# A change to a kernel

A Trainium2 kernel in Tile. Each change is traced through the code before it is run; then its result is given, and at the end why.

## The inputs

From the reference program:

~~~python
kernel_name = 'mk_seq_preln_d1_jaxref_r4_85541d'
_drawn_inputs = setup_inputs
def setup_inputs(seed: int=0):
    np.random.seed(seed)
    _w = jnp.asarray
    def _L0_attn_setup():
        import jax, jax.numpy as jnp
        import numpy as np
        B, T, D, H = (64, 128, 256, 256)
        key = jax.random.key(seed)
        k1, k2, k3 = jax.random.split(key, 3)
        scale = 0.02
        return {'x': jax.random.normal(k1, (B, T, D), dtype=jnp.float32), 'Wi': jax.random.normal(k2, (H, D), dtype=jnp.float32) * scale, 'bi': jnp.zeros((H,), dtype=jnp.float32), 'Wh': jax.random.normal(k3, (H, H), dtype=jnp.float32) * scale, 'bh': jnp.zeros((H,), dtype=jnp.float32)}
    _L0_attn_in = _L0_attn_setup()
    def _L0_ffn_setup():
        import jax, jax.numpy as jnp
        import numpy as np
        B, T, D = (4, 512, 256)
        H, DH, E, SEL = (8, 64, 5, 2)
        def _topk_mask(logits, k):
            _, idx = jax.lax.top_k(logits, k)
            return jnp.sum(jax.nn.one_hot(idx, logits.shape[-1], dtype=logits.dtype), axis=-2)
        key = jax.random.key(seed)
        ks = jax.random.split(key, 7)
        s = 0.02
        x = jax.random.normal(ks[0], (B, T, D), dtype=jnp.float32)
        Wq = jax.random.normal(ks[1], (D, H * DH), dtype=jnp.float32) * s
        Wk = jax.random.normal(ks[2], (D, H * DH), dtype=jnp.float32) * s
        Ws = jax.random.normal(ks[3], (D, H * E), dtype=jnp.float32) * s
        Wd = jax.random.normal(ks[4], (D, H * E), dtype=jnp.float32) * s
        Wv = jax.random.normal(ks[5], (E, D, DH), dtype=jnp.float32) * s
        Wo = jax.random.normal(ks[6], (E, DH, D), dtype=jnp.float32) * s
        return {'x': x, 'Wq': Wq, 'Wk': Wk, 'Ws': Ws, 'Wd': Wd, 'Wv': Wv, 'Wo': Wo}
    _L0_ffn_in = _L0_ffn_setup()
    _d = {'L0_attn_x': _L0_attn_in['x'], 'L0_attn_Wi': _L0_attn_in['Wi'], 'L0_attn_bi': _L0_attn_in['bi'], 'L0_attn_Wh': _L0_attn_in['Wh'], 'L0_attn_bh': _L0_attn_in['bh'], 'L0_ffn_Wq': _L0_ffn_in['Wq'], 'L0_ffn_Wk': _L0_ffn_in['Wk'], 'L0_ffn_Ws': _L0_ffn_in['Ws'], 'L0_ffn_Wd': _L0_ffn_in['Wd'], 'L0_ffn_Wv': _L0_ffn_in['Wv'], 'L0_ffn_Wo': _L0_ffn_in['Wo']}
    _x0 = _d['L0_attn_x']
    _d['L0_attn_x'] = jax.random.normal(jax.random.fold_in(jax.random.key(seed), 1), (2, 2048, 256), dtype=_x0.dtype)
    del _x0
    return _d
def setup_inputs(seed=0):
    import zlib
    import numpy as np
    out = dict(_drawn_inputs(seed))
    spreads = {'L0_attn_bi': (0.0, 0.1), 'L0_attn_bh': (0.0, 0.1)}
    factors = {'L0_ffn_Wq': 8.0,
     'L0_ffn_Wk': 8.0,
     'L0_ffn_Ws': 7.448,
     'L0_ffn_Wd': 5.795,
     'L0_ffn_Wv': 2.752,
     'L0_ffn_Wo': 2.773}
    for name, (base, spread) in spreads.items():
        noise = np.random.default_rng([zlib.crc32(name.encode()), seed]).standard_normal(out[name].shape)
        drawn = base * np.exp(spread * noise) if base else spread * noise
        out[name] = jnp.asarray(drawn.astype(out[name].dtype))
    for name, factor in factors.items():
        out[name] = (out[name] * factor).astype(out[name].dtype)
    return out
~~~

## The kernel

This version passes the check below.

~~~python
from contextlib import ExitStack
import concourse.bass as bass
import concourse.tile as tile
from concourse import mybir
from concourse.masks import make_identity
from concourse._compat import with_exitstack
F32 = mybir.dt.float32
I32 = mybir.dt.int32
AF = mybir.ActivationFunctionType
ALU = mybir.AluOpType
AX = mybir.AxisListType
P = 128
EPS = 1e-5
PSUM = bass.MemoryType.PSUM
@with_exitstack
def rnn_then_switchhead_kernel(
    ctx: ExitStack,
    tc: tile.TileContext,
    x: bass.AP,
    WiT: bass.AP,
    bi: bass.AP,
    WhT: bass.AP,
    bh: bass.AP,
    Wq: bass.AP,
    Wk: bass.AP,
    Ws: bass.AP,
    Wd: bass.AP,
    Wv: bass.AP,
    Wo: bass.AP,
    out: bass.AP,
):
    nc = tc.nc
    B, T, D = x.shape
    E, _, DH = Wv.shape
    H = Wq.shape[1] // DH
    KC = D // P
    NCH = T // P
    NP = H // 2
    QB = 512
    NQ = T // QB
    QS = QB // P
    ED = E * DH
    HE = H * E
    SCALE = float(DH) ** -0.5
    const = ctx.enter_context(tc.tile_pool(name="const", bufs=1))
    keep = ctx.enter_context(tc.tile_pool(name="keep", bufs=1))
    early = ctx.enter_context(tc.tile_pool(name="early", bufs=1))
    rw = ctx.enter_context(ExitStack())
    rconst = rw.enter_context(tc.tile_pool(name="rconst", bufs=1))
    xt = []
    for c in range(NCH):
        t = rconst.tile([P, B, D], F32, tag=f"x{c}", name=f"x{c}")
        xt.append(t)
    dram = ctx.enter_context(tc.tile_pool(name="dram", bufs=1, space=bass.MemoryType.DRAM))
    x1d = dram.tile([NCH, P, B, D], F32, name="x1d")
    yd = dram.tile([B, T // 512, P, 4, E, DH], F32, name="yd")
    xvd = dram.tile([B, NCH // 4, P, 4, DH, E], F32, name="xvd")
    def load_x(c):
        nc.sync.dma_start(
            out=xt[c], in_=x.rearrange("b (n s) d -> s n b d", s=NCH)[c]
        )
    load_x(0)
    wi = rconst.tile([P, KC, D], F32, name="wi")
    wh = rconst.tile([P, KC, D], F32, name="wh")
    bias = rconst.tile([P, 2, KC], F32, name="bias")
    bsum = rconst.tile([P, KC], F32, name="bsum")
    nc.scalar.dma_start(out=wi, in_=WiT.rearrange("(c p) h -> p c h", p=P))
    nc.scalar.dma_start(out=wh, in_=WhT.rearrange("(c p) h -> p c h", p=P))
    with nc.allow_non_contiguous_dma(reason="two columns of biases"):
        nc.scalar.dma_start(out=bias[:, 0, :], in_=bi.rearrange("(c p) -> p c", p=P))
        nc.scalar.dma_start(out=bias[:, 1, :], in_=bh.rearrange("(c p) -> p c", p=P))
    ident = const.tile([P, P], F32, name="ident")
    make_identity(nc, ident)
    for c in range(1, NCH):
        load_x(c)
    wsd = const.tile([P, KC, 2 * HE], F32, name="wsd")
    nc.scalar.dma_start(out=wsd[:, :, 0:HE], in_=Ws.rearrange("(c p) g -> p c g", p=P))
    nc.scalar.dma_start(out=wsd[:, :, HE:], in_=Wd.rearrange("(c p) g -> p c g", p=P))
    wq = const.tile([P, KC, H * DH], F32, name="wq")
    wk = const.tile([P, KC, H * DH], F32, name="wk")
    wv = const.tile([P, KC, E, DH], F32, name="wv")
    wo = const.tile([P, (ED + P - 1) // P, D], F32, name="wo")
    nc.sync.dma_start(out=wq, in_=Wq.rearrange("(c p) h -> p c h", p=P))
    nc.sync.dma_start(out=wk, in_=Wk.rearrange("(c p) h -> p c h", p=P))
    for kc in range(KC):
        nc.sync.dma_start(
            out=wv[:, kc], in_=Wv[:, kc * P : (kc + 1) * P, :].rearrange("e p k -> p e k")
        )
    wo_rows = Wo.rearrange("e k d -> (e k) d")
    o_chunks = [(i, min(P, ED - i)) for i in range(0, ED, P)]
    nc.vector.memset(wo[:, len(o_chunks) - 1, :], 0.0)
    for i, (r0, n) in enumerate(o_chunks):
        nc.sync.dma_start(out=wo[0:n, i, :], in_=wo_rows[r0 : r0 + n, :])
    ones32 = const.tile([P, 32], F32, name="ones32")
    nc.vector.memset(ones32, 1.0)
    ramp = const.tile([P, E], F32, name="ramp")
    for e in range(E):
        nc.vector.memset(ramp[:, e : e + 1], float(e))
    xn2T = keep.tile([P, KC, B, T], F32, name="xn2T")
    gates_all = keep.tile([P, NCH, B, 2 * HE], F32, name="gates_all")
    ps_m = ctx.enter_context(tc.tile_pool(name="ps_m", bufs=2, space=PSUM))
    def misc(shape, nm):
        return ps_m.tile(shape, F32, tag="m", name=nm)
    heads = [(b, h) for b in range(B) for h in range(H)]
    HC = NCH // 2
    k_of, q_of = {}, {}
    def keys(i, part):
        b, h = heads[i]
        if part == 0:
            k_of[i] = early.tile([P, HC, P], F32, tag="k", bufs=2, name=f"k{i}")
        pk = misc([P, HC // 2, P], f"pk{i}_{part}")
        c0 = part * HC
        xc = xn2T[:, :, b, :].rearrange("p k (c o n) -> p k c o n", o=2, n=P)
        for kc in range(KC):
            for o in range(2):
                for g in range(0, DH, 32):
                    at_col = o * DH + g
                    nc.tensor.matmul(
                        pk[at_col : at_col + 32],
                        lhsT=wk[:, kc, h * DH + g : h * DH + g + 32],
                        rhs=xc[:, kc, c0 // 2 : (c0 + HC) // 2, o, :],
                        start=kc == 0,
                        stop=kc == KC - 1,
                        tile_position=(0, at_col),
                    )
        nc.scalar.copy(k_of[i][:, c0 // 2 : (c0 + HC) // 2, :], pk)
    def queries(i, part):
        b, h = heads[i]
        pq = misc([P, QB], f"pq{i}_{part}")
        for kc in range(KC):
            for o in range(2):
                n = 2 * part + o
                for g in range(0, DH, 32):
                    at_col = o * DH + g
                    nc.tensor.matmul(
                        pq[at_col : at_col + 32, :],
                        lhsT=wq[:, kc, h * DH + g : h * DH + g + 32],
                        rhs=xn2T[:, kc, b, n * QB : (n + 1) * QB],
                        start=kc == 0,
                        stop=kc == KC - 1,
                        tile_position=(0, at_col),
                    )
        q = early.tile([P, QB], F32, tag="q", bufs=2, name=f"q{i}_{part}")
        qs = early.tile([P, QB], F32, tag="qs", bufs=2, name=f"qs{i}_{part}")
        nc.scalar.mul(q, pq, SCALE)
        nc.sync.dma_start(out=qs[0:DH, :], in_=q[DH:P, :])
        nc.sync.dma_start(out=qs[DH:P, :], in_=q[0:DH, :])
        q_of[i, 2 * part] = (q, qs)
        q_of[i, 2 * part + 1] = (qs, q)
    def stats(pool, mv, src, nm):
        st = pool.tile([P, 6], F32, tag="ln_st", name=f"st{nm}")
        nc.vector.bn_stats(st, src)
        nc.vector.bn_aggr(mv, st)
    def guess(pool, mv, n, nm):
        neg = pool.tile([P, n], F32, tag=f"ln_m{n}", name=f"m{nm}")
        nc.vector.tensor_scalar(neg, mv[:, :, 0], -1.0, None, ALU.mult)
        v = pool.tile([P, n], F32, tag=f"ln_v{n}", name=f"v{nm}")
        nc.vector.tensor_scalar(v, mv[:, :, 1], EPS, None, ALU.add)
        half = pool.tile([P, n], I32, tag=f"ln_i{n}", name=f"i{nm}")
        nc.vector.tensor_scalar(half, v.bitcast(I32), 1, None, ALU.logical_shift_right)
        y = pool.tile([P, n], I32, tag=f"ln_y{n}", name=f"y{nm}")
        nc.vector.tensor_scalar(y, half, -1.0, float(0x5F3759DF), ALU.mult, ALU.add)
        return neg, v, y.bitcast(F32)
    def newton(pool, v, y, n, steps, nm):
        for k in steps:
            a = pool.tile([P, n], F32, tag=f"ln_a{n}", name=f"a{nm}_{k}")
            nc.vector.scalar_tensor_tensor(a, y, -0.5, y, ALU.mult, ALU.mult)
            h = pool.tile([P, n], F32, tag=f"ln_h{n}", name=f"h{nm}_{k}")
            nc.vector.tensor_tensor(h, a, v, ALU.mult)
            z = pool.tile([P, n], F32, tag=f"ln_z{n}", name=f"z{nm}_{k}")
            nc.vector.scalar_tensor_tensor(z, h, 1.5, y, ALU.add, ALU.mult)
            y = z
        return y
    def scales(pool, mv, n, nm):
        neg, v, y = guess(pool, mv, n, nm)
        return neg, newton(pool, v, y, n, range(3), nm)
    def normalize(dst, src, neg, y, k, eng=nc.gpsimd):
        eng.tensor_scalar(
            dst, src, neg[:, k : k + 1], y[:, k : k + 1], ALU.add, ALU.mult
        )
    def choose(pool, b, c0, n, half, nm, logits):
        gl = gates_all[:, c0 : c0 + n, b, half * HE : (half + 1) * HE]
        g = gl.rearrange("p c (h e) -> p c h e", e=E)
        nc.scalar.copy(logits, gl)
        g0 = logits.rearrange("p c (h e) -> p c h e", e=E)
        rank = pool.tile([P, n, H, E], F32, tag="rank", bufs=1, name=f"rank{nm}")
        nc.gpsimd.tensor_copy(
            rank.rearrange("p c h e -> p (c h) e"),
            ramp.unsqueeze(1).to_broadcast([P, n * H, E]),
        )
        if not half:
            sg = pool.tile([P, n, HE], F32, tag="sg", bufs=2, name=f"sg{nm}")
            nc.scalar.activation(sg, gl, AF.Tanh, scale=0.5)
        later = []
        for d in range(1, E):
            a = pool.tile([P, n, H, E - d], F32, tag=f"later{d}", bufs=1 + (d > 1), name=f"lt{nm}_{d}")
            nc.vector.tensor_tensor(a, g0[:, :, :, d:E], g[:, :, :, 0 : E - d], ALU.is_gt)
            later.append(a)
        def count(d):
            lo, hi = rank[:, :, :, 0 : E - d], rank[:, :, :, d:E]
            nc.gpsimd.tensor_tensor(lo, lo, later[d - 1], ALU.add)
            nc.gpsimd.tensor_tensor(hi, hi, later[d - 1], ALU.subtract)
        def take():
            rank_ = rank.rearrange("p c h e -> p c (h e)")
            if half:
                nc.gpsimd.tensor_scalar(gl, rank_, 1.5, None, ALU.is_lt)
                return
            nc.gpsimd.tensor_scalar(sg, sg, 0.5, 0.5, ALU.mult, ALU.add)
            nc.gpsimd.tensor_scalar(rank_, rank_, 1.5, None, ALU.is_lt)
            nc.gpsimd.tensor_tensor(gl, rank_, sg, ALU.mult)
        return [lambda d=d: count(d) for d in range(1, E)] + [take]
    S = NCH
    NS = P
    NEWTON = 3
    rst = rw.enter_context(tc.tile_pool(name="rst", bufs=1))
    xi = rst.tile([P, KC, S, B, NS], F32, name="xi")
    hs = rst.tile([P, KC, S, B, NS], F32, name="hs")
    ends = rst.tile([P, KC, B, NS + 1], F32, name="ends")
    ones = rst.tile([P, 1], F32, name="ones")
    nc.gpsimd.memset(ends, 0.0)
    nc.gpsimd.memset(ones, 1.0)
    with tc.tile_pool(name="prep", bufs=3) as pp, tc.tile_pool(
        name="lna", bufs=3
    ) as lnp, tc.tile_pool(name="ps_xi", bufs=3, space=PSUM) as ps_xi, tc.tile_pool(
        name="ps_t", bufs=3, space=PSUM
    ) as ps_t, tc.manual_schedule():
        norm_of, turned = {}, {}
        def measure(c0, n):
            mv = pp.tile([P, n * B, 2], F32, tag=f"mv{n}", name=f"mva{c0}")
            for c in range(c0, c0 + n):
                for b in range(B):
                    stats(lnp, mv[:, (c - c0) * B + b, :], xt[c][:, b, :], f"a{c}_{b}")
            neg, y = scales(lnp, mv, n * B, f"a{c0}")
            for c in range(c0, c0 + n):
                norm_of[c] = neg, y, (c - c0) * B
        def turn_in(c):
            neg, y, k = norm_of.pop(c)
            xn = pp.tile([P, B, D], F32, tag="xn", bufs=2, name=f"xn{c}")
            tp = ps_t.tile([P, KC, B, P], F32, tag="tp", name=f"tpa{c}")
            for b in range(B):
                normalize(xn[:, b, :], xt[c][:, b, :], neg, y, k + b)
                for kc in range(KC):
                    nc.tensor.transpose(tp[:, kc, b, :], xn[:, b, kc * P : (kc + 1) * P], ident)
            turned[c] = pp.tile([P, KC, B, P], F32, tag="xnT", bufs=2, name=f"xnT{c}")
            nc.scalar.copy(turned[c], tp)
        def project_in(c):
            xnT = turned.pop(c)
            for mc in range(KC):
                px = ps_xi.tile([P, B, P], F32, tag="px", name=f"px{c}_{mc}")
                for kc in range(KC):
                    nc.tensor.matmul(
                        px.rearrange("p b n -> p (b n)"),
                        lhsT=wi[:, kc, mc * P : (mc + 1) * P],
                        rhs=xnT[:, kc].rearrange("p b n -> p (b n)"),
                        start=kc == 0,
                        stop=kc == KC - 1,
                    )
                nc.scalar.activation(xi[:, mc, c], px, AF.Identity, bias=bsum[:, mc : mc + 1])
        groups, c0 = [], 0
        for n in (1, 1, 2, 3, 4, 5):
            groups.append((c0, n))
            c0 += n
        assert c0 == NCH
        measure(*groups.pop(0))
        nc.vector.tensor_tensor(bsum, bias[:, 0, :], bias[:, 1, :], ALU.add)
        for c in range(NCH):
            while groups and groups[0][0] <= c + 2:
                measure(*groups.pop(0))
            if c == 0:
                turn_in(0)
                project_in(0)
            if c + 1 < NCH:
                turn_in(c + 1)
            if c:
                project_in(c)
    TOL = 4 * 2.0**-23
    GC = NCH // 2
    SKIP = 3
    EARLY = S - 1
    sp = rw.enter_context(tc.tile_pool(name="step", bufs=3))
    lnp = rw.enter_context(tc.tile_pool(name="ln", bufs=2))
    ps_t = ctx.enter_context(ExitStack())
    pst = ps_t.enter_context(tc.tile_pool(name="ps_tb", bufs=2, space=PSUM))
    mv2 = [sp.tile([P, GC, 2], F32, tag=f"mv{g}", bufs=1, name=f"mvb{g}") for g in range(2)]
    tp_of, root_of = {}, {}
    def step(nm, s, prev, h, ps_h):
        for b in range(B):
            if prev is None:
                for mc in range(KC):
                    nc.scalar.activation(h[:, mc, b, :], xi[:, mc, s, b, :], AF.Tanh)
                continue
            pre = sp.tile([P, KC, NS], F32, tag=f"pre{b}", name=f"pre{nm}_{s}_{b}")
            for mc in range(KC):
                ph = ps_h.tile([P, NS], F32, tag=f"ph{b}_{mc}", name=f"ph{nm}_{s}_{b}_{mc}")
                for kc in range(KC):
                    nc.tensor.matmul(
                        ph,
                        lhsT=wh[:, kc, mc * P : (mc + 1) * P],
                        rhs=prev(kc, b),
                        start=kc == 0,
                        stop=kc == KC - 1,
                    )
                nc.vector.tensor_tensor(pre[:, mc, :], ph, xi[:, mc, s, b, :], ALU.add)
                nc.scalar.activation(h[:, mc, b, :], pre[:, mc, :], AF.Tanh)
    def run(nm, from_zero, keep_states, ps_h, beside=None):
        prev = None if from_zero else (lambda kc, b: ends[:, kc, b, 0:NS])
        for s in range(SKIP if from_zero else 0, S):
            if keep_states:
                h = hs[:, :, s]
            elif s == S - 1:
                h = ends[:, :, :, 1:]
            else:
                h = sp.tile([P, KC, B, NS], F32, tag="h", name=f"h{nm}_{s}")
            step(nm, s, prev, h, ps_h)
            if beside:
                beside(s)
            prev = lambda kc, b, h=h: h[:, kc, b, :]
    def turn_back(c, nm, eng=None):
        tp = pst.tile([P, B, KC, P], F32, tag="tp", name=f"tpb{nm}{c}")
        for b in range(B):
            for kc in range(KC):
                nc.tensor.transpose(tp[:, b, kc, :], hs[:, kc, c, b, :], ident)
        tp = tp.rearrange("p b c d -> p b (c d)")
        if eng is nc.vector:
            nc.vector.tensor_tensor(xt[c], xt[c], tp, ALU.add)
        else:
            hv = sp.tile([P, B, D], F32, tag="hv", bufs=2, name=f"hv{nm}{c}")
            nc.scalar.copy(hv, tp)
            nc.gpsimd.tensor_tensor(xt[c], xt[c], hv, ALU.add)
        nc.sync.dma_start(out=x1d[c], in_=xt[c])
    def stats_back(c, nm):
        stats(lnp, mv2[c // GC][:, c % GC, :], xt[c][:, 0, :], f"b{nm}{c}")
    def roots(mv, n, nm, pool=lnp, split=False):
        ps = misc([P, 4, n], f"rt{nm}")
        m, v, z = ps[:, 0], ps[:, 1], (ps[:, 2], ps[:, 3])
        r = pool.tile([P, 6, n], F32, tag=f"root{n}", bufs=2 if pool is lnp else 1, name=f"root{nm}")
        half, a, i = r[:, 3], r[:, 4], r[:, 5].bitcast(I32)
        nc.vector.tensor_scalar(m, mv[:, :, 0], -1.0, None, ALU.mult)
        nc.vector.tensor_scalar(v, mv[:, :, 1], EPS, None, ALU.add)
        nc.vector.tensor_scalar(half, v, -0.5, None, ALU.mult)
        nc.vector.tensor_scalar(i, v.bitcast(I32), 1, None, ALU.logical_shift_right)
        y = z[0]
        nc.vector.tensor_scalar(y.bitcast(I32), i, -1.0, float(0x5F3759DF), ALU.mult, ALU.add)
        nc.vector.tensor_copy(r[:, 0], m)
        yield
        for k in range(NEWTON):
            if y is None:
                z = misc([P, 2, n], f"ru{nm}")
                y = z[:, 0]
                nc.vector.tensor_copy(y, r[:, 1])
                z = y, z[:, 1]
            nc.vector.tensor_tensor(a, half, y, ALU.mult)
            nc.vector.tensor_tensor(a, a, y, ALU.mult)
            o = z[1] if y is z[0] else z[0]
            nc.vector.scalar_tensor_tensor(o, a, 1.5, y, ALU.add, ALU.mult)
            y = o
            if split and k == 0:
                nc.vector.tensor_copy(r[:, 1], y)
                y = None
            yield
        nc.vector.tensor_copy(r[:, 1], y)
        nc.vector.tensor_tensor(r[:, 2], r[:, 0], y, ALU.mult)
        yield r[:, 0], r[:, 1], r[:, 2]
    def norm_back(c, nm, eng):
        neg, y, off = root_of[c // GC]
        xn = sp.tile([P, 2, D], F32, tag="xn2", bufs=GC // 2, name=f"xn2{nm}_{c}")
        for o in range(2):
            x1, k = xt[c + o][:, 0, :], c % GC + o
            if eng[o] is nc.scalar:
                nc.scalar.activation(
                    xn[:, o, :], x1, AF.Identity, bias=off[:, k : k + 1], scale=y[:, k : k + 1]
                )
            else:
                normalize(xn[:, o, :], x1, neg, y, k, eng[o])
        return xn
    def turn_norm(c, xn, nm):
        tp = pst.tile([P, KC, 2, P], F32, tag="tp", name=f"tpc{nm}{c}")
        for o in range(2):
            for kc in range(KC):
                nc.tensor.transpose(tp[:, kc, o, :], xn[:, o, kc * P : (kc + 1) * P], ident)
        nc.scalar.copy(
            xn2T[:, :, 0, c * P : (c + 2) * P], tp.rearrange("p k o n -> p k (o n)")
        )
    pool2 = (nc.gpsimd, nc.gpsimd)
    xn_of = {}
    def beside(s):
        if s >= 1:
            turn_back(s - 1, "b")
        if s >= 2:
            stats_back(s - 2, "b")
        if s == GC + 2:
            root_of["todo"] = roots(mv2[0], GC, "b")
            next(root_of["todo"])
            next(root_of["todo"])
        if s == GC + 3:
            next(root_of["todo"])
            next(root_of["todo"])
        if s == GC + 4:
            *_, root_of[0] = root_of["todo"]
        if s >= GC + 4:
            c = 2 * (s - GC - 4)
            xn_of[c] = norm_back(c, "b", (nc.scalar, nc.gpsimd))
    def logits(c0, nm, between=None):
        pg = misc([P, 4, 2 * HE], f"pg{nm}{c0}")
        for c in range(c0, c0 + 4):
            for kc in range(KC):
                nc.tensor.matmul(
                    pg[:, c - c0, :],
                    lhsT=xn2T[:, kc, 0, c * P : (c + 1) * P],
                    rhs=wsd[:, kc, :],
                    start=kc == 0,
                    stop=kc == KC - 1,
                )
            if between and c == c0 + 1:
                between()
        nc.scalar.copy(gates_all[:, c0 : c0 + 4, 0, :], pg)
    with tc.tile_pool(name="ps_h", bufs=1, space=PSUM) as ps_h:
        with tc.manual_schedule():
            run("a", True, False, ps_h)
            run("b", False, True, ps_h, beside)
            N = KC * B * NS
            off = sp.tile([P, KC, B, NS], F32, tag="off", bufs=1, name="off")
            nc.vector.tensor_tensor(off, hs[:, :, S - 1], ends[:, :, :, 1:], ALU.subtract)
            good = sp.tile([P, KC, B, NS], F32, tag="good", bufs=1, name="good")
            nc.vector.tensor_scalar(good, off, TOL, None, ALU.is_le)
            nc.vector.scalar_tensor_tensor(good, off, -TOL, good, ALU.is_ge, ALU.mult)
            count = sp.tile([P, 1], F32, tag="count", bufs=1, name="count")
            nc.vector.tensor_reduce(count, good.rearrange("p c b n -> p (c b n)"), AX.X, ALU.add)
            turn_norm(0, xn_of.pop(0), "b")
            turn_back(S - 1, "b", nc.vector)
            for c in range(2, GC, 2):
                turn_norm(c, xn_of.pop(c), "b")
            pc = misc([1, 1], "pc")
            logits(
                0, "b",
                lambda: nc.tensor.matmul(pc, lhsT=count, rhs=ones, start=True, stop=True),
            )
            stats_back(EARLY - 1, "b")
            again = sp.tile([1, 1], I32, tag="again", bufs=1, name="again")
            nc.vector.tensor_scalar(again, pc, float(P * N) - 0.5, None, ALU.is_lt)
        flag = nc.values_load(again[0:1, 0:1], min_val=0, max_val=1)
        with tc.If(flag > 0):
            for c in range(S):
                load_x(c)
            with tc.For_i(0, NS - 1, 1):
                nc.vector.tensor_copy(ends[:, :, :, 1:], hs[:, :, S - 1])
                run("c", False, True, ps_h)
            for c in range(S):
                turn_back(c, "c")
                if c < EARLY:
                    stats_back(c, "c")
            *_, root_of[0] = roots(mv2[0], GC, "c")
            for c in range(0, GC, 2):
                turn_norm(c, norm_back(c, "c", pool2), "c")
            logits(0, "c")
    with tc.manual_schedule():
        stats_back(S - 1, "d")
        *_, root_of[1] = roots(mv2[1], GC, "d")
        for c in range(GC, S, 2):
            xn_of[c] = norm_back(c, "d", (nc.vector, nc.gpsimd))
        queries(0, 0)
        keys(0, 0)
        logits(4, "d")
        for c in range(GC, S, 2):
            turn_norm(c, xn_of.pop(c), "d")
    ps_t.close()
    rw.close()
    U_T = NCH // 4
    LAG = U_T + 2
    RING = (LAG + 4, LAG + 3)
    big = ctx.enter_context(tc.tile_pool(name="big", bufs=1))
    ap = ctx.enter_context(tc.tile_pool(name="attn", bufs=2))
    four = ctx.enter_context(tc.tile_pool(name="four", bufs=1))
    ps_s = ctx.enter_context(tc.tile_pool(name="ps_s", bufs=2, space=PSUM))
    ps_o = ctx.enter_context(tc.tile_pool(name="ps_o", bufs=1, space=PSUM))
    units = [(i, n) for i in range(len(heads)) for n in range(NQ)]
    NT = len(units) * U_T
    v_of, xq_of, y_of = {}, {}, {}
    ring, m_of, mm_of, mx_of, top_of, o_of, den_of = {}, {}, {}, {}, {}, {}, {}
    def by_quarters(dst, b, c, w):
        for kc in range(KC):
            for g in range(0, P, 32):
                nc.tensor.matmul(
                    dst[g : g + 32],
                    lhsT=xn2T[:, kc, b, c * P + g : c * P + g + 32],
                    rhs=w[:, kc],
                    start=kc == 0,
                    stop=kc == KC - 1,
                    tile_position=(0, g),
                )
    def experts(b, c):
        pv = misc([P, E, DH], f"pv{b}_{c}")
        by_quarters(pv.rearrange("p e k -> p (e k)"), b, c, wv.rearrange("p c e k -> p c (e k)"))
        xw = ap.tile([P, DH, E], F32, tag="xw", bufs=2, name=f"xw{b}_{c}")
        nc.scalar.copy(xw, pv.rearrange("p e k -> p k e"))
        nc.sync.dma_start(out=xvd[b, c // 4, :, c % 4], in_=xw)
    def first_experts(c):
        part = c // 4
        if c % 4 == 0:
            tag = ("y", "y", "xq", "pro")[part]
            xq_of[0, part] = four.tile([P, 4, DH, E], F32, tag=tag, bufs=1 + (tag == "y"), name=f"xf{part}")
        xq = xq_of[0, part]
        pv = ps_o.tile([P, E, DH], F32, tag="d", name=f"pvf{c}") if c % 2 else misc([P, E, DH], f"pvf{c}")
        by_quarters(pv.rearrange("p e k -> p (e k)"), 0, c, wv.rearrange("p c e k -> p c (e k)"))
        nc.scalar.copy(xq[:, c % 4], pv.rearrange("p e k -> p k e"))
        if c % 4 == 3:
            nc.sync.dma_start(out=xvd[0, part], in_=xq)
    def fetch(i, part):
        xq = four.tile([P, 4, DH, E], F32, tag="xq", bufs=1, name=f"xq{i}_{part}")
        nc.sync.dma_start(out=xq, in_=xvd[heads[i][0], part])
        xq_of[i, part] = xq
    def mix(i, part):
        b, h = heads[i]
        if part == 0:
            v_of[i] = ap.tile([P, NCH, DH], F32, tag="v", name=f"v{i}")
        w = gates_all[:, 4 * part : 4 * part + 4, b, h * E : (h + 1) * E]
        wp = misc([P, 4, E], f"wp{i}_{part}")
        nc.vector.tensor_copy(wp, w)
        xq = xq_of[i, part]
        nc.vector.tensor_tensor(
            xq, xq, wp.unsqueeze(2).to_broadcast([P, 4, DH, E]), ALU.mult
        )
    def mix_sum(i, part):
        xq = xq_of.pop((i, part))
        nc.vector.tensor_reduce(v_of[i][:, 4 * part : 4 * part + 4, :], xq, AX.X, ALU.add)
    def scores(t):
        i, n = units[t // HC]
        c = t % HC
        ss = ps_s.tile([P, 2, QB], F32, tag="s", name=f"s{t}")
        for o in range(2):
            half = slice(o * DH, (o + 1) * DH)
            nc.tensor.matmul(
                ss[:, o, :],
                lhsT=k_of[i][half, c, :],
                rhs=q_of[i, n][o][half, :],
                start=True,
                stop=True,
            )
        return ss
    def stage(t, ss):
        p = ap.tile([P, 2, QB], F32, tag=f"p{t % 2}", bufs=RING[t % 2], name=f"p{t}")
        nc.scalar.copy(p, ss)
        ring[t] = p
    def largest(t, ss):
        u, c = t // HC, t % HC
        if c == 1:
            m_of[u] = ap.tile([P, 2, QB], F32, tag="mx", bufs=1, name=f"m{u}")
        m = m_of[u]
        if c != HC - 2:
            nc.vector.tensor_tensor(m, ss, ring[t - 1] if c == 1 else m, ALU.max)
            return
        half = misc([P, QB], f"mh{u}")
        nc.vector.tensor_tensor(half, ss[:, 0, :], m[:, 0, :], ALU.max)
        nc.vector.tensor_tensor(m[:, 1, :], ss[:, 1, :], m[:, 1, :], ALU.max)
        mm_of[u] = ap.tile([P, QB], F32, tag="mm", bufs=1, name=f"mm{u}")
        nc.vector.tensor_tensor(mm_of[u], half, m[:, 1, :], ALU.max)
        m_of.pop(u)
    def turn_max(u):
        pm = misc([P, QS, P], f"pm{u}")
        mm = mm_of.pop(u)
        for s in range(QS):
            nc.tensor.transpose(pm[:, s, :], mm[:, s * P : (s + 1) * P], ident)
        mx_of[u] = (pm, ap.tile([P, QS], F32, tag="mq", name=f"mq{u}"))
    def reduce_max(u):
        pm, mq = mx_of[u]
        nc.vector.tensor_reduce(mq, pm, AX.X, ALU.max)
    def spread_max(u):
        _, mq = mx_of.pop(u)
        if u == len(units) - 1:
            pt = ps_s.tile([P, 2, QB], F32, tag="s", name=f"pt{u}")[:, 0, :]
            pt = pt.rearrange("p (s q) -> p s q", q=P)
        else:
            pt = misc([P, QS, P], f"pt{u}")
        for s in range(QS):
            nc.tensor.transpose(pt[:, s, :], mq[:, s : s + 1].to_broadcast([P, P]), ident)
        pt = pt.rearrange("p s q -> p (s q)")
        top_of[u] = (pt, ap.tile([P, QB], F32, tag="top", name=f"top{u}"))
        nc.scalar.copy(top_of[u][1], pt)
    def subtract(t):
        u, c = t // HC, t % HC
        p = ring[t]
        last = u == len(units) - 1 and c % 2 == 0
        eng, top = (nc.vector, top_of[u][0]) if c < 2 or last else (nc.gpsimd, top_of[u][1])
        eng.tensor_tensor(p, p, top.unsqueeze(1).to_broadcast([P, 2, QB]), ALU.subtract)
    def exponential(t):
        nc.scalar.activation(ring[t], ring[t], AF.Exp)
    def products(t):
        u, c = t // HC, t % HC
        i, _ = units[u]
        if c == 0:
            o_of[u] = ps_o.tile([P, QB], F32, tag="o", name=f"o{u}")
        for o in range(2):
            for g in range(0, DH, 32):
                at_col = o * DH + g
                nc.tensor.matmul(
                    o_of[u][at_col : at_col + 32, :],
                    lhsT=v_of[i][:, 2 * c + o, g : g + 32],
                    rhs=ring[t][:, o, :],
                    start=c == 0,
                    stop=c == HC - 1,
                    tile_position=(0, at_col),
                )
    def fold(t):
        nc.gpsimd.dma_start(out=ring[t], in_=ring.pop(t + 1), accum_op=ALU.add)
    def sums(t, t1, first, last):
        u = t // HC
        if first:
            den_of[u] = ps_o.tile([P, QB], F32, tag="d", name=f"d{u}")
        for g in range(4):
            nc.tensor.matmul(
                den_of[u][32 * g : 32 * (g + 1), :],
                lhsT=ones32,
                rhs=ring[(t, t1)[g // 2]][:, g % 2, :],
                start=first,
                stop=last,
                tile_position=(0, 32 * g),
            )
        ring.pop(t)
        ring.pop(t1)
    def take(u):
        o = o_of.pop(u)
        os = ap.tile([P, QB], F32, tag="os", bufs=1, name=f"os{u}")
        nc.scalar.copy(os[0:DH, :], o[0:DH, :])
        nc.vector.tensor_tensor(os[0:DH, :], o[DH:P, :], os[0:DH, :], ALU.add)
        o_of["s", u] = os
    def take_sums(u):
        d, os = den_of.pop(u), o_of["s", u]
        nc.scalar.copy(os[DH:P, :], d[DH:P, :])
        nc.vector.tensor_tensor(os[DH:P, :], d[0:DH, :], os[DH:P, :], ALU.add)
    def weigh(u):
        i, n = units[u]
        b, h = heads[i]
        os = o_of.pop(("s", u))
        po = misc([P, QS, P], f"po{u}")
        for s in range(QS):
            nc.tensor.transpose(po[:, s, :], os[:, s * P : (s + 1) * P], ident)
        den = ap.tile([P, QS], F32, tag="den", name=f"den{u}")
        nc.vector.tensor_reduce(
            den, po.rearrange("p s (g r) -> p s g r", r=32)[:, :, 2:4, 0], AX.X, ALU.add
        )
        rec = po[:, :, DH + 1 : DH + 2]
        nc.vector.reciprocal(rec, den.unsqueeze(2))
        mask = gates_all[:, n * QS : (n + 1) * QS, b, HE + h * E : HE + (h + 1) * E]
        mr = ap.tile([P, QS, E], F32, tag="mr", name=f"mr{u}")
        nc.vector.tensor_tensor(mr, rec.to_broadcast([P, QS, E]), mask, ALU.mult)
        return po, mr
    def masked(dst, po, mr, s, n):
        nc.vector.tensor_tensor(
            dst,
            po[:, s : s + n, 0:DH].unsqueeze(2).to_broadcast([P, n, E, DH]),
            mr[:, s : s + n].unsqueeze(3).to_broadcast([P, n, E, DH]),
            ALU.mult,
        )
    def close(u):
        i, n = units[u]
        b, h = heads[i]
        po, mr = weigh(u)
        pr = four.tile([P, QS, E, DH], F32, tag="pro", bufs=1, name=f"pro{u}")
        masked(pr, po, mr, 0, QS)
        o_of["p", u] = pr
    def fetch_y(u):
        i, n = units[u]
        b, _ = heads[i]
        y_of[b, n] = four.tile([P, QS, E, DH], F32, tag="y", bufs=2, name=f"y{b}_{n}")
        nc.sync.dma_start(out=y_of[b, n], in_=yd[b, n])
    def close_last(u):
        i, n = units[u]
        b, _ = heads[i]
        po, mr = weigh(u)
        y = y_of[b, n]
        pr = four.tile([P, QS, E, DH], F32, tag="pro", bufs=1, name=f"pro{u}")
        for s in range(QS):
            masked(pr[:, s : s + 1], po, mr, s, 1)
            nc.vector.tensor_tensor(y[:, s], y[:, s], pr[:, s], ALU.add)
    def gather(u):
        i, n = units[u]
        b, h = heads[i]
        pr = o_of.pop(("p", u))
        if h == 0:
            nc.sync.dma_start(out=yd[b, n], in_=pr)
        elif h < H - 1:
            nc.gpsimd.dma_start(out=yd[b, n], in_=pr, accum_op=ALU.add)
        else:
            y = y_of[b, n]
            nc.gpsimd.tensor_tensor(y, y, pr, ALU.add)
    yT_of = {"n": 0}
    yT_all = [big.tile([P, len(o_chunks), P], F32, name=f"yT{k}") for k in range(2)]
    for yT in yT_all:
        nc.gpsimd.memset(yT[:, len(o_chunks) - 1, :], 0.0)
    def turn_out(b, c):
        yf = y_of[b, c // QS][:, c % QS].rearrange("p e k -> p (e k)")
        py = misc([P, len(o_chunks), P], f"py{b}_{c}")
        for k, (r0, m) in enumerate(o_chunks):
            nc.tensor.transpose(py[0:m, k, :], yf[:, r0 : r0 + m], ident)
        yT = yT_all[yT_of["n"] % 2]
        yT_of["n"] += 1
        full = sum(m == P for _, m in o_chunks)
        nc.scalar.copy(yT[:, 0:full, :], py[:, 0:full, :])
        for k, (r0, m) in enumerate(o_chunks):
            if m < P:
                nc.scalar.copy(yT[0:m, k, :], py[0:m, k, :])
        z = ap.tile([P, D], F32, tag="z", name=f"z{b}_{c}")
        nc.sync.dma_start(out=z, in_=x1d[c, :, b, :])
        yT_of[b, c] = (yT, z)
    def project_out(b, c):
        yT, z = yT_of.pop((b, c))
        pz = misc([P, D], f"pz{b}_{c}")
        for k, (r0, m) in enumerate(o_chunks):
            for g in range(0, P, 32):
                nc.tensor.matmul(
                    pz[g : g + 32],
                    lhsT=yT[:, k, g : g + 32],
                    rhs=wo[:, k, :],
                    start=k == 0,
                    stop=k == len(o_chunks) - 1,
                    tile_position=(0, g),
                )
        nc.vector.tensor_tensor(z, pz, z, ALU.add)
        nc.sync.dma_start(out=out[b].rearrange("(n s) d -> s n d", s=NCH)[c], in_=z)
    late = {}
    def load_late(b, c):
        late["x", c] = ap.tile([P, D], F32, tag="xl", name=f"xl{b}_{c}_{len(late)}")
        nc.sync.dma_start(out=late["x", c], in_=x1d[c, :, b, :])
    def stats_late(b, c):
        if c == 0:
            late["mv"] = ap.tile([P, NCH, 2], F32, tag="mvl", bufs=1, name=f"mvl{b}")
        stats(ap, late["mv"][:, c, :], late["x", c], f"l{b}_{c}")
    def scales_late(b, part):
        if part == 0:
            late["r"] = roots(late["mv"], NCH, f"l{b}", ap, True)
            next(late["r"])
            next(late["r"])
        else:
            *_, late["s"] = late["r"]
    def normalize_late(b, c):
        normalize(late["x", c], late["x", c], *late["s"][:2], c)
    def turn_late(b, c):
        tp = misc([P, KC, P], f"tpl{b}_{c}")
        for kc in range(KC):
            nc.tensor.transpose(tp[:, kc, :], late["x", c][:, kc * P : (kc + 1) * P], ident)
        nc.scalar.copy(xn2T[:, :, b, c * P : (c + 1) * P], tp)
    def logits_late(b, c):
        pg = misc([P, 2 * HE], f"pgl{b}_{c}")
        by_quarters(pg, b, c, wsd)
        nc.scalar.copy(gates_all[:, c, b, :], pg)
    def logits_first(c0):
        pg = misc([P, 4, 2 * HE], f"pgf{c0}")
        for c in range(c0, c0 + 4):
            for kc in range(KC):
                nc.tensor.matmul(
                    pg[:, c - c0, :],
                    lhsT=xn2T[:, kc, 0, c * P : (c + 1) * P],
                    rhs=wsd[:, kc, :],
                    start=kc == 0,
                    stop=kc == KC - 1,
                )
        nc.scalar.copy(gates_all[:, c0 : c0 + 4, 0, :], pg)
    def gates(b, part, half, at_once):
        logits = misc([P, HC, HE], f"lg{b}_{part}_{half}")
        todo = choose(ap, b, part * HC, HC, half, f"{b}_{part}_{half}", logits)
        for f in todo if at_once else ():
            f()
        late["c"] = [] if at_once else todo
    def gates_go_on():
        late["c"].pop(0)()
    before, first_behind, behind = {}, {}, {}
    def at(table, T, f, *a):
        table.setdefault(T, []).append(lambda: f(*a))
    H_T = NQ * U_T
    for part in range(2):
        at(behind, part, logits_first, HC + 4 * part)
    for part in range(2):
        at(behind, 1 + part, gates, 0, part, 0, True)
        at(behind, 4 + 6 * part, gates, 0, part, 1, False)
        for k in range(E):
            at(behind, 5 + 6 * part + k, gates_go_on)
    for i, (b, h) in enumerate(heads):
        T0 = i * H_T
        if i == 0:
            at(before, 0, keys, 0, 1)
            for c in range(NCH):
                at(behind, (c + 2) // 3, first_experts, c)
        else:
            at(before, T0 - 2 * U_T + 2, keys, i, 0)
            at(before, T0 - 2 * U_T + 3, queries, i, 0)
            at(before, T0 - U_T + 2, keys, i, 1)
        at(before, T0 + 2, queries, i, 1)
        for part in range(4):
            if i == 0:
                at(behind, (3, 5, 6, 7)[part], mix, i, part)
                at(behind, (3, 5, 6, 7)[part], mix_sum, i, part)
            else:
                T = max(T0 + U_T * (part - 3) + 2, LAG + 2)
                at(behind, T - 1, fetch, i, part)
                at(behind, T, mix, i, part)
                at(before, T + 1, mix_sum, i, part)
        if h == H - 3 and b + 1 < B:
            for c in range(NCH):
                T = T0 + c // 2 * U_T + 1
                at(before if c % 2 else behind, T + c % 2, experts, b + 1, c)
    for b in range(1, B):
        T0 = (b - 1) * H * H_T + 2 * LAG + 3
        for c in range(NCH):
            T = T0 + c // 2 * U_T
            at(behind, T - 2 + c % 2, load_late, b, c)
            at(behind, T, stats_late, b, c)
        T0 += NCH // 2 * U_T
        for part in range(2):
            at(behind, T0 + 3, scales_late, b, part)
            T0 += U_T
        for c in range(NCH):
            T = T0 + c // 2 * U_T + c % 2
            at(behind, T - 2, load_late, b, c)
            at(behind, T, normalize_late, b, c)
            at(behind, T + 2, turn_late, b, c)
            at(behind if c % 2 else before, T + 3, logits_late, b, c)
        T0 += 2 * NCH + U_T
        for part in range(2):
            for half in range(2):
                at(behind, T0, gates, b, part, half, False)
                for k in range(E):
                    at(behind, T0 + 1 + k, gates_go_on)
                T0 += 2 * U_T
        assert T0 <= b * H * H_T
    for u, (i, n) in enumerate(units):
        b, h = heads[i]
        T1 = (u + 1) * U_T
        at(first_behind, T1, spread_max, u)
        outs = [(b, n * QS + s) for s in range(QS)]
        if u == len(units) - 1:
            outs = [(b, c) for c in range(n * QS - QS, n * QS + QS)]
            todo = [(turn_out, *outs[0])]
            for k, o in enumerate(outs):
                todo += [(turn_out, *x) for x in outs[k + 1 : k + 2]] + [(project_out, *o)]
            at(behind, T1 + LAG - 1, fetch_y, u)
            for x in todo[:3] + [(take_sums, u), (close_last, u)] + todo[3:]:
                at(behind, T1 + LAG, *x)
            continue
        at(behind, T1 + LAG + 1, take_sums, u)
        at(behind, T1 + LAG + 2, close, u)
        at(behind, T1 + LAG + 3, gather, u)
        if h == H - 1:
            at(behind, T1 + LAG, fetch_y, u)
            if u < len(units) - 2:
                T = T1 + LAG + 4
                for o, t, p in zip(outs, (0, 1, 3, 3), (1, 2, 3, 4)):
                    at(before if o[1] % QS == 2 else behind, T + t, turn_out, *o)
                    at(behind if o[1] % QS == 2 else before, T + p, project_out, *o)
    with tc.manual_schedule():
        for T in range(NT + LAG + 1):
            new = (2 * T, 2 * T + 1) if T < NT else ()
            sub = [t for t in (2 * (T - LAG + 1), 2 * (T - LAG + 1) + 1) if 0 <= t < 2 * NT]
            old = [t for t in (2 * (T - LAG), 2 * (T - LAG) + 1) if 0 <= t < 2 * NT]
            u_old = (T - LAG) // U_T - 1
            done = (T - LAG) % U_T == 0 and 0 <= u_old < len(units)
            fresh = sub and sub[0] % HC == 0
            if done:
                take(u_old)
            if old:
                exponential(old[1])
            ss = [scores(t) for t in new]
            if new:
                stage(new[0], ss[0])
            if T % U_T == 0:
                if new:
                    stage(new[1], ss[1])
                if 0 < T <= NT:
                    turn_max(T // U_T - 1)
                    reduce_max(T // U_T - 1)
                if new:
                    largest(new[1], ss[1])
            elif new:
                largest(new[1], ss[1])
                stage(new[1], ss[1])
            if fresh:
                subtract(sub[0])
            if T % U_T and new:
                largest(new[0], ss[0])
            if fresh:
                subtract(sub[1])
            if sub and not fresh:
                subtract(sub[0])
            k = T - LAG
            if 0 < k < NT - U_T + 1:
                fold(2 * (k - 1))
            if sub and not fresh:
                subtract(sub[1])
            for f in before.pop(T, []):
                f()
            for t in old:
                products(t)
            if 3 <= k and k % 2 and k - 3 < NT - U_T:
                t = 2 * (k - 3)
                sums(t, t + 2, t % HC == 0, t % HC != 0)
            if NT - 2 <= k < NT:
                t0 = 2 * (NT - U_T)
                for t in range(t0, t0 + 4, 2) if k == NT - 2 else ():
                    sums(t, t + 1, t == t0, False)
                sums(2 * k, 2 * k + 1, False, k == NT - 1)
            if sub:
                exponential(sub[0])
            for f in first_behind.pop(T, []) + behind.pop(T, []):
                f()
        assert not before and not behind and not first_behind
def kernel(
    L0_attn_x,
    L0_attn_Wi,
    L0_attn_bi,
    L0_attn_Wh,
    L0_attn_bh,
    L0_ffn_Wq,
    L0_ffn_Wk,
    L0_ffn_Ws,
    L0_ffn_Wd,
    L0_ffn_Wv,
    L0_ffn_Wo,
):
    import numpy as np
    import concourse.bacc as bacc
    from concourse.bass_utils import run_bass_kernel_spmd
    ins = {
        "x": L0_attn_x,
        "WiT": np.asarray(L0_attn_Wi).T,
        "bi": L0_attn_bi,
        "WhT": np.asarray(L0_attn_Wh).T,
        "bh": L0_attn_bh,
        "Wq": L0_ffn_Wq,
        "Wk": L0_ffn_Wk,
        "Ws": L0_ffn_Ws,
        "Wd": L0_ffn_Wd,
        "Wv": L0_ffn_Wv,
        "Wo": L0_ffn_Wo,
    }
    nc = bacc.Bacc("TRN2", target_bir_lowering=False, num_devices=1)
    arrays, args = {}, []
    for name, a in ins.items():
        a = np.ascontiguousarray(a)
        arrays[f"in_{name}"] = a
        args.append(
            nc.dram_tensor(f"in_{name}", a.shape, mybir.dt.from_np(a.dtype), kind="ExternalInput").ap()
        )
    o = nc.dram_tensor("out_0", tuple(L0_attn_x.shape), F32, kind="ExternalOutput").ap()
    with tile.TileContext(nc) as tc:
        rnn_then_switchhead_kernel(tc, *args, o)
    r = run_bass_kernel_spmd(nc, [arrays], core_ids=[0])
    return r.results[0]["out_0"]
~~~

## The check

Each version is built for the chip and then run in the instruction-level simulator with its race detector on. The run must end, and the outputs must be finite and agree with the reference within bounds. A version can fail by a data race, a semaphore race, a deadlock, NaN or inf, wrong values, a read of memory that it has not written, or a refusal by the build. The simulator fills memory that was never written with NaN and refuses most reads of bytes that still belong to an earlier tile. Tile gives a tile its slot at its first write; tiles of one tag take their slots in the order in which the code first writes them, while other ready work may be reordered; a deadlock over slots is found when the kernel is built.

## Change 1, to the kernel above

~~~diff
--- before.py
+++ after.py
@@ -193,7 +193,7 @@
             nc.scalar.activation(sg, gl, AF.Tanh, scale=0.5)
         later = []
         for d in range(1, E):
-            a = pool.tile([P, n, H, E - d], F32, tag=f"later{d}", bufs=1 + (d > 1), name=f"lt{nm}_{d}")
+            a = pool.tile([P, n, H, E - d], F32, tag=f"later{d}", bufs=1 + (1 < d < 4), name=f"lt{nm}_{d}")
             nc.vector.tensor_tensor(a, g0[:, :, :, d:E], g[:, :, :, 0 : E - d], ALU.is_gt)
             later.append(a)
         def count(d):
@@ -663,7 +663,7 @@
         b, _ = heads[i]
         y_of[b, n] = four.tile([P, QS, E, DH], F32, tag="y", bufs=2, name=f"y{b}_{n}")
         nc.sync.dma_start(out=y_of[b, n], in_=yd[b, n])
-    def close_last(u):
+    def close_last(u, outs):
         i, n = units[u]
         b, _ = heads[i]
         po, mr = weigh(u)
@@ -672,6 +672,11 @@
         for s in range(QS):
             masked(pr[:, s : s + 1], po, mr, s, 1)
             nc.vector.tensor_tensor(y[:, s], y[:, s], pr[:, s], ALU.add)
+        for s in range(QS):
+            turn_out(*outs[s], True)
+            if s:
+                project_out(*outs[s - 1])
+        project_out(*outs[-1])
     def gather(u):
         i, n = units[u]
         b, h = heads[i]
@@ -687,9 +692,13 @@
     yT_all = [big.tile([P, len(o_chunks), P], F32, name=f"yT{k}") for k in range(2)]
     for yT in yT_all:
         nc.gpsimd.memset(yT[:, len(o_chunks) - 1, :], 0.0)
-    def turn_out(b, c):
+    def turn_out(b, c, spare=False):
         yf = y_of[b, c // QS][:, c % QS].rearrange("p e k -> p (e k)")
-        py = misc([P, len(o_chunks), P], f"py{b}_{c}")
+        if spare:
+            py = ps_s.tile([P, 2, QB], F32, tag="s", name=f"py{b}_{c}")[:, 0, : len(o_chunks) * P]
+            py = py.rearrange("p (k n) -> p k n", n=P)
+        else:
+            py = misc([P, len(o_chunks), P], f"py{b}_{c}")
         for k, (r0, m) in enumerate(o_chunks):
             nc.tensor.transpose(py[0:m, k, :], yf[:, r0 : r0 + m], ident)
         yT = yT_all[yT_of["n"] % 2]
@@ -699,7 +708,7 @@
         for k, (r0, m) in enumerate(o_chunks):
             if m < P:
                 nc.scalar.copy(yT[0:m, k, :], py[0:m, k, :])
-        z = ap.tile([P, D], F32, tag="z", name=f"z{b}_{c}")
+        z = ap.tile([P, D], F32, tag="z", bufs=3, name=f"z{b}_{c}")
         nc.sync.dma_start(out=z, in_=x1d[c, :, b, :])
         yT_of[b, c] = (yT, z)
     def project_out(b, c):
@@ -828,24 +837,33 @@
         at(first_behind, T1, spread_max, u)
         outs = [(b, n * QS + s) for s in range(QS)]
         if u == len(units) - 1:
-            outs = [(b, c) for c in range(n * QS - QS, n * QS + QS)]
-            todo = [(turn_out, *outs[0])]
-            for k, o in enumerate(outs):
-                todo += [(turn_out, *x) for x in outs[k + 1 : k + 2]] + [(project_out, *o)]
-            at(behind, T1 + LAG - 1, fetch_y, u)
-            for x in todo[:3] + [(take_sums, u), (close_last, u)] + todo[3:]:
-                at(behind, T1 + LAG, *x)
+            at(behind, T1 + LAG - 2, fetch_y, u)
+            at(behind, T1 + LAG, take_sums, u)
             continue
         at(behind, T1 + LAG + 1, take_sums, u)
+        if h == H - 1:
+            at(behind, T1 + LAG, fetch_y, u)
+        if u == len(units) - 2:
+            at(behind, T1 + LAG + 1, close, u)
+            at(behind, T1 + LAG + 1, gather, u)
+            continue
         at(behind, T1 + LAG + 2, close, u)
+        if u == len(units) - 3:
+            at(behind, T1 + LAG + 2, gather, u)
+            continue
         at(behind, T1 + LAG + 3, gather, u)
         if h == H - 1:
-            at(behind, T1 + LAG, fetch_y, u)
-            if u < len(units) - 2:
-                T = T1 + LAG + 4
-                for o, t, p in zip(outs, (0, 1, 3, 3), (1, 2, 3, 4)):
-                    at(before if o[1] % QS == 2 else behind, T + t, turn_out, *o)
-                    at(behind if o[1] % QS == 2 else before, T + p, project_out, *o)
+            T = T1 + LAG + 4
+            for o, t, p in zip(outs, (0, 1, 3, 3), (1, 2, 3, 4)):
+                at(before if o[1] % QS == 2 else behind, T + t, turn_out, *o)
+                at(behind if o[1] % QS == 2 else before, T + p, project_out, *o)
+    last = [(B - 1, c) for c in range(NCH - 3 * QS, NCH)]
+    for k in range(0, 2 * QS, 2):
+        T = NT + 2 + k // 2
+        for o in last[k : k + 2]:
+            at(behind, T, turn_out, *o, o[1] % 2 == 0)
+            at(behind if T == NT + LAG - 1 else before, T + 1, project_out, *o)
+    at(behind, NT + LAG, close_last, len(units) - 1, last[2 * QS :])
     with tc.manual_schedule():
         for T in range(NT + LAG + 1):
             new = (2 * T, 2 * T + 1) if T < NT else ()
@@ -856,7 +874,7 @@
             fresh = sub and sub[0] % HC == 0
             if done:
                 take(u_old)
-            if old:
+            if old and T < NT + 2:
                 exponential(old[1])
             ss = [scores(t) for t in new]
             if new:
@@ -878,13 +896,16 @@
                 largest(new[0], ss[0])
             if fresh:
                 subtract(sub[1])
-            if sub and not fresh:
+            if sub and not fresh and T < NT + LAG - 2:
                 subtract(sub[0])
             k = T - LAG
             if 0 < k < NT - U_T + 1:
                 fold(2 * (k - 1))
-            if sub and not fresh:
+            if sub and not fresh and T < NT + LAG - 2:
                 subtract(sub[1])
+            if T == NT + LAG - 3:
+                subtract(sub[0] + 2)
+                subtract(sub[1] + 2)
             for f in before.pop(T, []):
                 f()
             for t in old:
@@ -897,8 +918,13 @@
                 for t in range(t0, t0 + 4, 2) if k == NT - 2 else ():
                     sums(t, t + 1, t == t0, False)
                 sums(2 * k, 2 * k + 1, False, k == NT - 1)
-            if sub:
+            if sub and T < NT + LAG - 2:
                 exponential(sub[0])
+            if NT < T < NT + LAG - 2:
+                exponential(sub[1])
+            if T == NT + LAG - 3:
+                exponential(sub[0] + 2)
+                exponential(sub[1] + 2)
             for f in first_behind.pop(T, []) + behind.pop(T, []):
                 f()
         assert not before and not behind and not first_behind
~~~

### Trace

1. Hunks in the diff's order.
 - `choose`: tag `later4` goes from 2 buffers to 1; `later2` and `later3` keep 2.
 - `close_last(u, outs)`: now also turns and projects four chunks.
 - `turn_out(..., spare)`: `py` may come from `ps_s` tag `s` instead of `ps_m` tag `m`.
 - `z`: 2 buffers become 3.
 - Schedule of units 61, 62, 63: `fetch_y`, `close`, `gather`, `turn_out` and `project_out` move; a list `last` is added.
 - Main loop: `exponential` and `subtract` of the last unit come earlier.

2. Constants: E=5, H=8, DH=64, NCH=16, U_T=4, LAG=6, HC=8, 64 units, NT=256; T runs 0 to 262. `last` holds (1,4) to (1,15).

3. SBUF space. Does `z` with 3 buffers fit? In bytes per partition after `rw.close()`:
 - const: 512+640+4096+4096+2560+3072+128+32 = 15136.
 - keep: 32768+10240 = 43008.
 - early: 8192+4096+4096 = 16384.
 - big: 3072. four: 5120+10240+5120 = 20480.
 - attn: later 1024+1536+1024+256 = 3840; rank 1280; sg 2560; xw 2560; v 8192; p0 40960; p1 36864; mx 4096; mm 2048; mq 64; top 4096; os 2048; den 64; mr 192; z 3072; xl 2048; mvl 128; ln_st 64; root 384. Sum 114560.
 Total 212640. The Trainium skill's SBUF page puts usable space at about 208 KiB. That leaves about 200 bytes. The net growth is 1024-256 = 768. It fits on this count, but a small reserve by the builder would use the margin up, so a residual doubt stays.

4. `later4` with one buffer. Can a new `choose` write it before the old is read? `count(4)` is the fourth entry of the list, popped at T0+4. The next `gates` comes at T0+8 for batch 1, and for batch 0 at 4 then 10 with pops at 5..9. The `at_once` calls finish within themselves. The reader always precedes the next writer in program order, as for `later1`, so no cycle forms.

5. Subtracts. For T>=5 `sub` = 2(T-5), 2(T-5)+1. Unit 63 is t=504..511.
 - T=257: fresh, 504 and 505 (both vector, c<2).
 - T=258: 506, 507. T=259: 508, 509 under `T < NT + LAG - 2` = 260, then `sub[0] + 2` = 510 and 511.
 - T=260: `sub`=[510,511], guard false. T=261: `sub` empty.
 Each is subtracted once. The scores were staged by T=255 and `spread_max(63)` ran at T=256, so the operands exist.

6. Exponentials. T=256: `old[1]`=501, then 502. T=257: `old[1]`=503 (257<258), then 504, then 505 under `NT < T`. T=258: `old[1]`=505 is skipped; 506, 507. T=259: 508, 509, 510, 511. T=260 and later: none. Each once, each after its subtract. Products: 504/505 at T=258, 510/511 at T=261, always later. `fold(502)` at T=258 follows the exponential of 503 and the products at T=257.

7. `ps_s` slots, 2 buffers. Could `py` wait on `pt`, which later subtracts still read? Slots in order: s510 A, s511 B at T=255; `pt` of unit 63 takes one, A, at T=256; `py` (1,4) at T=258 takes B; `py` (1,6) at T=259 needs A or B. The last vector reader of `pt` is subtract(510), at T=259 ahead of the `behind` functions; 511 takes the SBUF `top`. B was also read by the copies of (1,4). So both are free without any later instruction. Had 510 stayed at T=260, a slot could still come from B. Afterwards 8, 10, 12, 13, 14, 15 each end their reads inside `turn_out`.
 The slice `[:, 0, :384]` is 1536 bytes, one bank. PE writes it and ScalarE reads it, which is legal.

8. `ps_m`, 2 buffers. In the tail `po`, `py` and `pz` each live inside one function. The long `pt` of unit 62 spans T=252 to 253, where `close(60)` is placed as before. Nothing extra lands there.

9. Unit 62. `take(62)` at T=258. The final sums: 2(k-3)=500 at k=253, T=259, before `behind`. `behind[259]` is take_sums, close, gather, then turn_out (1,6), (1,7). `fetch_y(62)` is at T=258, so `y_of[1, 2]` exists. `pro` was last read by gather(61) at T=256. Unit 61: take_sums 255, fetch 254, close and gather 256 in that order.

10. Tag `y`, 2 buffers: y(1,0) at 250, y(1,1) at 254, y(1,2) at 258, y(1,3) at 260. The third needs y(1,0), last read by turn_out (1,3) at T=257. The fourth needs y(1,1), last read by turn_out (1,7) at T=259. Both releases precede. The DRAM side: the last accumulate into `yd[1, 3]` is gather(59) at T=249, ahead of the read at 260, and Tile tracks that tile.

11. Chunks. (1,0..3) turn at 254, 255, 257, 257 and project at 255, 256, 257, 258. Then 4,5 at 258; 6,7 at 259; 8,9 at 260; 10,11 at 261. They project in `before` at 259, 260, 261, and in `behind` at 262 for 10,11. (1,8) at T=260 follows gather(62). 12..15 run in `close_last`. All sixteen are written once. Batch 0's units 28..31 keep their branch and times.

12. `yT_all` parity. (1,4) and (1,5) overwrite the buffers of (1,2) and (1,3), projected by T=258 `before`. Within `close_last`: turn 12, turn 13, project 12, turn 14, project 13, turn 15, project 14, project 15. Each overwrite comes after the projection two earlier. `behind[262]` is take_sums(63), project 10, project 11, close_last, so 12 and 13 find free buffers. `z` never has more than 2 live at a write.

13. Unit 63. den is opened at T=260 after take_sums(62) at T=259 read the sole `d` slot; sums end at T=261. `take(63)` at T=262 writes `os` after weigh(62) at 259. `close_last` has y(1,3) from T=260 and a free `pro`. `last[2 * QS :]` is (1,12..15). `subtract` and `sums` use their own local `last`, so the new outer name does not interfere. The closing assert holds, since no key exceeds 262.

14. Weighing. No order, slot cycle or value fault appears. The riskiest new access is `py` in the `ps_s` slots beside the live `pt`; the other slot, B, free without any later instruction, closes it. The one open point is the thin SBUF margin of about 200 bytes. The forecast is a pass.

Verdict before the run: it passes the check (chance of passing: 88 in 100).

### Result

The version passed the check. It also gave the right result on a Trainium2 chip.

## Why change 1 passed

A near version deadlocked:

~~~text
DeadlockException: Deadlock detected!
Tile z1_5_14210 (needed by I-14211, InstDMACopy from kernel.py::713) is waiting for a slot of tag 'z' of pool 'attn' (bufs=2); all of that tag's slots are held by z1_3_14194, z1_4_14202.
Tile pz1_7_14310 (needed by I-14311, InstMatmult from kernel.py::720) is waiting for a slot of tag 'm' of pool 'ps_m' (bufs=2); all of that tag's slots are held by pz1_5_14249, pz1_6_14295.
If the tiles on a line above must be live at the same time, raise bufs= for their tag or give some of them another tag.
  line 961, in kernel: with tile.TileContext(nc) as tc:
~~~

From that version to this one (the hunks that bear on the fault; 7 others are left out):

~~~diff
--- before.py
+++ after.py
@@ -710,5 +709,5 @@
             if m < P:
                 nc.scalar.copy(yT[0:m, k, :], py[0:m, k, :])
-        z = ap.tile([P, D], F32, tag="z", name=f"z{b}_{c}")
+        z = ap.tile([P, D], F32, tag="z", bufs=3, name=f"z{b}_{c}")
         nc.sync.dma_start(out=z, in_=x1d[c, :, b, :])
         yT_of[b, c] = (yT, z)
@@ -860,9 +860,9 @@
     last = [(B - 1, c) for c in range(NCH - 3 * QS, NCH)]
     for k in range(0, 2 * QS, 2):
-        T = NT + 1 + k // 2 + k // QS
+        T = NT + 2 + k // 2
         for o in last[k : k + 2]:
-            at(behind, T, turn_out, *o, True)
+            at(behind, T, turn_out, *o, o[1] % 2 == 0)
             at(behind if T == NT + LAG - 1 else before, T + 1, project_out, *o)
-    at(behind, NT + LAG, close_parts, len(units) - 1, last[2 * QS :])
+    at(behind, NT + LAG, close_last, len(units) - 1, last[2 * QS :])
     with tc.manual_schedule():
         for T in range(NT + LAG + 1):
~~~

The place most likely to break is the hand-off to chunks (1,4) and (1,5). `T = NT + 2 + k // 2` turns them behind T=258, after `before` at 258 has projected (1,3). At most two `z` tiles are then open at any write. `yT_all[yT_of["n"] % 2]` likewise overwrites a buffer only after its projection.

The near version had `T = NT + 1 + k // 2 + k // QS`, which gives T=257 for k=0. Behind 257 it turned (1,3), (1,4) and (1,5) in a row, with two `z` buffers. The message shows this: z1_5 waits while z1_3 and z1_4 hold the slots. Under `manual_schedule` the store that frees z1_3 stands on the sync queue after the load of z1_5, so neither can proceed. The pz1_7 line is likely a consequence: pz1_5 is added to z1_5, and pz1_6 stands behind it.

The deciding rule comes from the message and the code: a tile of a tag waits for a slot whose release stands later in the same issue order. The change also sets `bufs=3` on `z`. By count, the later T alone suffices with two (not run). A third buffer alone would leave (1,5) overwriting the `yT` of (1,3) before its projection (not run).

The trace in hindsight. The forecast was right. Step 12 decided it: "`z` never has more than 2 live at a write" recounts correctly through (1,15), and so does the `yT` order. Step 3's bytes recount to 212640 of about 208 KiB; the pass settles its doubt about a builder reserve for this build. Step 14 ranked `py` in `ps_s` as riskiest, whereas the near run broke on `z`, which step 12 had already closed. Step 7's letters A and B assume alternating slots. The trace named no second fault.

To carry over. When the work of a drained pipeline's tail is moved earlier, list per T the open tiles of each rotating tag, together with those of the preceding unit. Check that the release of the oldest stands before the write of the next on its queue.
